# A change to a kernel

A Trainium2 kernel in raw Bass. Each change is traced through the code before it is run; then its result is given, and at the end why.

## The inputs

The reference program's inputs, by name, type and shape:

~~~text
x: float32 [8, 128, 512]
ctx_4096: float32 [8, 128, 512]
L0_ffn_weight: float32 [512, 512]
L0_ffn_bias: float32 [512]
L1_xattn_Wq: float32 [512, 4096]
L1_xattn_bq: float32 [4096]
L1_xattn_Wkv: float32 [512, 2048]
L1_xattn_bkv: float32 [2048]
L1_xattn_Wo: float32 [4096, 512]
L1_xattn_bo: float32 [512]
L1_ffn_W_base: float32 [512, 512]
L1_ffn_b_base: float32 [512]
L1_ffn_W_gate: float32 [8, 512]
L1_ffn_W_thr: float32 [512]
L1_ffn_b_thr: float32 [1]
L1_ffn_A_w: float32 [8, 16, 512]
L1_ffn_B_w: float32 [8, 512, 16]
L2_xattn_Wt: float32 [128, 128]
L2_xattn_Wp: float32 [128, 128]
L2_xattn_Wg: float32 [128, 128]
L2_xattn_Wz: float32 [128, 16]
L2_xattn_gn_w: float32 [128]
L2_xattn_gn_b: float32 [128]
L2_ffn_up: float32 [16, 32, 128]
L2_ffn_down: float32 [16, 128, 32]
L2_ffn_perm: int32 [512]
L3_xattn_Wq: float32 [4096, 512]
L3_xattn_Wk: float32 [1024, 512]
L3_xattn_Wv: float32 [1024, 512]
L3_xattn_Wd: float32 [512, 4096]
L3_ffn_w1: float32 [1376, 512]
L3_ffn_w2: float32 [1376, 512]
L3_ffn_w3: float32 [512, 1376]
~~~

## The kernel

This version passes the check below. Parts that the changes do not touch are left out, as marked.

~~~python
from collections import namedtuple
from contextlib import ExitStack
import numpy as np
import concourse.bass as bass
from concourse import mybir
ALU = mybir.AluOpType
ACT = mybir.ActivationFunctionType
AX = mybir.AxisListType
F32, F32R, I32 = mybir.dt.float32, mybir.dt.float32r, mybir.dt.int32
P = 128
D = 512
K_CH = D // P
N_BATCH = 8
# ... lines 14 to 19 left out
class Steps:
    def __init__(self, sem, names):
        self.sem, self.names, self.at = sem, list(names), 0
    def done(self, instruction, name):
        assert self.names[self.at % len(self.names)] == name, (self.names[self.at % len(self.names)], name)
        self.at += 1
        instruction.then_inc(self.sem, 1)
    def value(self, name, k):
        return k * len(self.names) + (self.names.index(name) + 1)
def both(stage, *more):
    return [(s, j) for j in (0, 1) for s in (stage, *more)]
def hi_lo(t, *index):
    return [t[(slice(None), a) + index] for a in (0, 1)]
def product(pe, out, lhs, rhs, first=True, last=True):
    terms = [(a, b) for l, r in zip(lhs, rhs) for n, a in enumerate(l) for m, b in enumerate(r) if n + m < 2]
    for t, (a, b) in enumerate(terms):
        i = pe.matmul(out, a, b, start=first and t == 0, stop=last and t == len(terms) - 1)
    return i
# ... lines 38 to 51 left out
        self.var, self.rstd, self.tmp = (sb(name + x, [P, 2]) for x in ("_var", "_rstd", "_tmp"))
# ... lines 53 to 100 left out
def sign_shift(bound):
# ... lines 102 to 104 left out
    for i in range(1, 4096):
        s = f(1 + i / 1024)
        low, high = f(s * b), f(s * above)
# ... lines 108 to 113 left out
def wide(t):
# ... lines 115 to 125 left out
class SignedTiles:
# ... lines 127 to 129 left out
    def __init__(self, nc, stack, held, name, codes, first, total):
        self.src, self.dst = codes
        self.first, self.total = first, total
        sb = lambda n, shape, dt=F32: stack.enter_context(nc.sbuf_tensor(name + n, shape, dt))
        sem = lambda n: held.enter_context(nc.semaphore(name + n))
# ... lines 135 to 139 left out
        self.s_in, self.s_scaled, self.s_sign, self.s_step, self.s_coded, self.s_out = (
            sem(n) for n in ("in", "scaled", "sign", "step", "coded", "out"))
# ... lines 142 to 184 left out
class SharedTiles:
    PER = 2
    UNITS = 8
    SIGNS = 14
    def __init__(self, nc, stack, held, name, codes, first, total):
        self.src, self.dst = codes
        self.first, self.total = first, total
        sb = lambda n, shape: stack.enter_context(nc.sbuf_tensor(name + n, shape, F32))
        sem = lambda n: held.enter_context(nc.semaphore(name + n))
# ... lines 194 to 198 left out
        self.s_in, self.s_scaled, self.s_sign, self.s_step, self.s_coded, self.s_out = (
            sem(n) for n in ("in", "scaled", "sign", "step", "coded", "out"))
# ... lines 201 to 243 left out
QUAD = 4
class QuadNorm:
    def __init__(self, sb, name):
        self.stats = sb(name + "_stats", [P, QUAD, 6])
        self.mv = sb(name + "_mean_var", [P, QUAD, 2])
        self.var, self.rstd, self.tmp = (sb(name + x, [P, QUAD]) for x in ("_var", "_rstd", "_tmp"))
    def rates(self, dve, xs):
        for j in range(QUAD):
            dve.bn_stats(self.stats[:, j], xs[j])
        dve.drain()
        self.rates_of_stats(dve)
    def rates_of_stats(self, dve):
        for j in range(QUAD):
            dve.bn_aggr(self.mv[:, j], self.stats[:, j])
        dve.drain()
        dve.tensor_scalar(self.var[:], self.mv[:, :, 1], EPS, None, ALU.add)
        dve.drain()
        inverse_root(dve, self.rstd[:], self.var[:], self.tmp[:])
    def apply(self, dve, out, x, j):
        return dve.tensor_scalar(out, x, self.mv[:, j, 0:1], self.rstd[:, j:j + 1], ALU.subtract, ALU.mult)
# ... lines 264 to 268 left out
        at = next(threads[t], None)
# ... lines 270 to 275 left out
    for at in thread:
        yield time + at
Programs = namedtuple("Programs", "sync gpsimd tensor scalar vector")
def correlation_and_quantized_ffn(nc, held, resid, xnT, w):
    NAMES = ["qa", "qb", "va", "vb", "voa", "vob", "woa", "wob", "icorr", "ieven", "iodd"]
    SPEC = ("va", "vb", "voa", "vob")
    LATER, PITCH = 15.0, 30.0
    PAD = 1500
    START = {"cs": (0.0, PITCH), "spec": (8.0, PITCH), "xs": (9.0, PITCH), "spec2": (11.5, PITCH), "rates1": (0.0, 0), "q": (15.0, PITCH),
# ... lines 285 to 288 left out
    PREPARED = {"dft": -4.0, "w8max": 16.6, "w8row": 16.7, "w8all": 16.8, "w8": 16.9}
    Q = range(QUAD)
    B = range(N_BATCH)
    def at(b, name):
        start, pitch = START[name]
        return start + pitch * (b % QUAD) + LATER * (b // QUAD)
    with ExitStack() as stack:
        sb = lambda name, shape, dt=F32: stack.enter_context(nc.sbuf_tensor("a_" + name, shape, dt))
        sem = lambda name: held.enter_context(nc.semaphore("a_" + name))
        two = lambda name, shape, dt=F32: [sb(f"{name}{t}", shape, dt) for t in (0, 1)]
        xn, xs = two("xn", [P, 2, D]), two("xs", [P, 2, 2, D], F32R)
        w8 = sb("w8", [P, K_CH, D], F32R)
        bias8, ident = sb("bias8", [P, D]), sb("ident", [P, P])
        norm = [QuadNorm(sb, f"norm{t}") for t in (0, 1)]
# ... lines 303 to 314 left out
        neg, wsum, wrec = sb("neg", [P, N_BATCH, 4]), sb("wsum", [P, 4]), sb("wrec", [P, N_BATCH, 4])
        top8, next8, ninth = sb("top8", [P, 4, 8]), sb("next8", [P, 4, 8]), sb("ninth", [P, 4, 8])
        cut, cut2 = sb("cut", [P, 4, P + 8]), sb("cut2", [P, 4, P + 8])
        ctx_in, cs = [ctx_in0, sb("ctx_in1", [P, 2, D])], [cs0, sb("cs1", [P, 2, 2, D], F32R)]
# ... lines 319 to 325 left out
        bank = lambda b, n: ps[:, QUAD * (b // QUAD) + n]
# ... lines 327 to 335 left out
        chunk = lambda c: slice(c * P, (c + 1) * P)
        s_ident, s_dft_in, s_w8_in, s_bias = sem("ident"), sem("dft_in"), sem("w8_in"), sem("bias")
# ... lines 338 to 346 left out
        dve_s = Steps(sem("dve"), ordered(q="prod", top="neg mask", wT="wT", we="we", wo="wo", x1="x1", xT="xT", x2="x2", xnT="xnT"))
        pool_s = Steps(sem("pool"), ordered(cs="cs", xs="xs", prod="psum plow", even="even", wesum="we welow", wosum="wo wolow", xT="x1b"))
        steps = {"pe": pe_s, "act": act_s, "dve": dve_s, "pool": pool_s}
        def waits(eng, b, *names):
            for who, name in names:
                s = steps[who]
                eng.wait_ge(s.sem, s.value((name, b), 0))
# ... lines 354 to 383 left out
                done(pool.tensor_tensor(halves(cs, b)[1], slot(ctx_in, b), halves(cs, b)[0], ALU.subtract), "cs")
                yield at(b, "xs")
                waits(pool, b, ("act", "xs"))
                done(pool.tensor_tensor(halves(xs, b)[1], slot(xn, b), halves(xs, b)[0], ALU.subtract), "xs")
# ... lines 388 to 403 left out
                    done(pool.tensor_tensor(wprod(b, part)[1], t[:, 0], wprod(b, part)[0], ALU.subtract), n + "low")
# ... lines 405 to 410 left out
        def tensor(pe):
# ... lines 412 to 418 left out
            def chain(b):
                done = lambda i, name: pe_s.done(i, (name, b))
                first, j = b // QUAD * QUAD, b % QUAD
                def turn(out, src, *wanted):
                    waits(pe, b, *wanted)
                    for c in range(4):
                        i = pe.transpose(out[:, chunk(c)], src(c), ident[:])
                    return i
# ... lines 427 to 548 left out
        def vector(dve):
# ... lines 550 to 574 left out
            def quad(t):
                n = norm[t]
                def rates():
# ... lines 578 to 591 left out
            def chain(b):
# ... lines 593 to 635 left out
                waits(dve, b, ("pe", "out"), ("act", "xn1"))
# ... lines 637 to 644 left out
                done(dve.scalar_tensor_tensor(x(b), bank(b, 2 + b % 2), w8_scale[:], x(b), ALU.mult, ALU.add), "x2")
# ... lines 646 to 651 left out
        def ready(eng, n):
            waits(eng, QUAD - 1 if n == 0 else N_BATCH - 1, ("dve", "xnT") if n == 3 else ("pe", "out"))
            if n == 2:
                waits(eng, QUAD - 1, ("dve", "xnT"))
    return Programs(sync, gpsimd, tensor, scalar, vector), ready
def grouped_attention(nc, held, T, READ, PITCH, LOWS, tag, resid, xnT, ctxT_dram, w, tables, codes, signed, shared, ready):
    rope = tables is not None
    biased = w.get("bq") is not None
    n_groups, n_heads = w["wq"].shape[0], w["wq"].shape[1]
    units = n_groups * N_BATCH
    scale = float(HEAD_DIM) ** -0.5
    HALF = 4
    TILES = 2
    RAW = 3
    WEIGHTS = [("q", 0), ("q", 1), ("q", 2), ("q", 3), ("k", 0), ("v", 0), ("o", 0), ("o", 1), ("o", 2), ("o", 3)]
    PER = len(WEIGHTS)
    with ExitStack() as stack:
        sb = lambda name, shape, dt=F32: stack.enter_context(nc.sbuf_tensor(tag + name, shape, dt))
        ps = lambda name, shape: stack.enter_context(nc.psum_tensor(tag + name, shape, F32))
        sem = lambda name: held.enter_context(nc.semaphore(tag + name))
# ... lines 672 to 674 left out
        if signed:
            st = SignedTiles(nc, stack, held, tag + "st_", codes, *signed)
        pt = SharedTiles(nc, stack, held, tag + "pt_", codes, *shared)
# ... lines 678 to 681 left out
        raw = sb("raw", [P, RAW, D])
        wq = sb("wq", [P, 2, n_heads, K_CH, P], F32R)
        wk = sb("wk", [P, 2, K_CH, P], F32R)
        with nc.sbuf_tensor(tag + "ctx_pad", [P, K_CH, N_BATCH * P], F32), nc.sbuf_tensor(tag + "ctx_raw", [P, K_CH, N_BATCH * P], F32) as ctx_raw:
# ... lines 686 to 697 stand in the diff
        qT = [sb("qT0", [P, 2, n_heads, HALF, P], F32R), qT1]
        kT0, vv0 = sb("kT0", [P, 2, HALF, P], F32R), sb("vv0", [P, 2, HALF, P], F32R)
        kT, vv = [kT0, sb("kT1", [P, 2, HALF, P], F32R)], [vv0, sb("vv1", [P, 2, HALF, P], F32R)]
# ... lines 701 to 706 stand in the diff
        sums = sb("sums", [P, 2, n_heads])
        recip = sb("recip", [P, 2, n_heads])
        ps_job = ps("ps_job", [P, 2, 512])
        ps_s = ps("ps_s", [P, 2, n_heads, P])
# ... lines 711 to 714 left out
        s_const = sem("const")
        s_raw, act_w, s_w = [sem(f"raw{j}") for j in range(RAW)], sem("act_w"), sem("w")
        pe_s, pe_t, pe_q, pe_kv, pe_o, pe_pv = (sem("pe_" + x) for x in ("s", "t", "q", "kv", "o", "pv"))
        act_vt, pe_vt = sem("act_vt"), sem("pe_vt")
        if biased:
            s_xb, s_bk = sem("xb"), sem("bk")
        act_t, act_e, act_q, act_kv, act_o = (sem("act_" + x) for x in ("t", "e", "q", "kv", "o"))
        dve_m, dve_t, dve_n, dve_q, dve_kv, dve_x, dve_o = (
# ... lines 723 to 757 left out
        EARLY = {-4: -20.0, -3: -18.0, -2: -10.0, -1: -5.0}
        def at(c, x):
            return T + 10.0 * c + x if c >= 0 else T + EARLY[c] + 0.2 * x
# ... lines 761 to 770 left out
        def sync(sp):
            def load(n):
# ... lines 773 to 777 left out
                dst = raw[:, n % RAW] if kind == "o" else raw[:, n % RAW].rearrange("p (k d) -> p k d", k=K_CH)
                sp.dma_start(dst, src).then_inc(s_raw[n % RAW], 16)
            def weights():
# ... lines 781 to 814 left out
        def split_lows(eng):
            for kind, n in SPLITS:
                yield split_at(kind, n) + 0.7
                if kind == "w":
                    high, dst, src = weight_parts(n)
# ... lines 820 to 824 left out
        def gpsimd(pool):
# ... lines 826 to 829 left out
            def low(n):
                high, dst, src = weight_parts(n)
# ... lines 832 to 958 left out
        def scalar(act):
# ... lines 960 to 963 left out
            def weight_high(n):
                dst, _, src = weight_parts(n)
# ... lines 966 to 1051 left out
        def vector(dve):
            def low(dst, src, high, bias=None):
# ... lines 1054 to 1069 left out
            for c in range(-HALF, units + 2):
# ... lines 1071 to 1092 left out
                if jobs_at(c) and rope and i > 1:
                    yield at(c, 2.3)
                    if i == 2:
                        dve.wait_ge(act_kv, kv_before(c))
                        low(kT[nhalf][:, 1], roped[:, (rots - 1) % 2], kT[nhalf][:, 0]).then_inc(dve_kv, 1)
                    else:
                        q_low(q_before(c) - 1, qT[nhalf], roped[:, (rots - 1) % 2], 3)
                if q_jobs(c) and rope:
                    yield at(c, 2.8)
                    if c == -HALF:
                        dve.wait_ge(s_const, 16 * n_const)
# ... lines 1104 to 1106 left out
                if valid(c, 0):
# ... lines 1108 to 1110 left out
                    dve.tensor_tensor(prob[:, c % 2], ps_s[:, c % 2], recip[:, c % 2].unsqueeze(2).broadcast_to([P, n_heads, P]),
                                      ALU.mult).then_inc(dve_n, 1)
                yield at(c, 4.2)
                if values_turn_at(c):
                    dve.wait_ge(act_kv, kv_before(c))
                    low(vv[1 - nhalf][:, 1], four(BANK_V), vv[1 - nhalf][:, 0]).then_inc(dve_kv, 1)
# ... lines 1117 to 1121 left out
                if jobs_at(c) and i == 1 and not rope:
                    dve.wait_ge(act_kv, kv_before(c) + 1)
                    low(kT[nhalf][:, 1], four(BANK_K), kT[nhalf][:, 0], k_bias(c)).then_inc(dve_kv, 1)
# ... lines 1125 to 1134 left out
                if valid(c, 2):
# ... lines 1136 to 1139 left out
                    dve.tensor_tensor(x_b, ps_o[:, c % 2], x_b, ALU.add).then_inc(dve_x, 1)
# ... lines 1141 to 1143 left out
                yield at(c, 9.5)
                if valid(c, 1):
                    dve.wait_ge(act_o, c)
# ... lines 1147 to 1157 stand in the diff
    GATES = E + 1
    NL = E * R + GATES + 1
# ... lines 1160 to 1204 stand in the diff
        xp = [xp0, sb("xp1", [P, 2, 4, QUAD * P], F32R)]
        g_sb = [g_sb0, g_sb1]
# ... lines 1207 to 1216 stand in the diff
        flat = lambda v: v if len(v.shape) == 2 else v.rearrange("p k n -> p (k n)")
        sources = {"wg": (wg, small[:, 2], s_small, 11), "wm": (wm, ps[:, 0, 0:P], s_wm, 0), "wp": (wp, small[:, 3], s_small, 11),
                   "wl": (wl, raw[:, 0, 0:low_cols], s_wide, 3), "wB": (wB, raw[:, 0, low_cols:low_cols + D], s_wide, 3),
                   "up": (up, raw[:, 0, low_cols + D:low_cols + D + up_cols], s_wide, 3), "wb": (wb, raw[:, 1], s_wb, 1),
                   "down": (down, raw[:, 2], s_down, 4)}
        def of(*names):
            return [(n, j) for n in names for j in J]
# ... lines 1224 to 1227 left out
                acted += ([("yT", c - 1)] if h % 4 == 3 and c else []) + [("gelu", h)] + ([("acts", h - 1)] if h else [])
        pe_s = [Steps(sem(f"pe{t}"), [(n, j) for j in J for n in ("g", "y")] + of("t1", "low") + [("hT", 0)] + of("ffn", "p")
                      + [("grp", 0)] + of("y2", "t3", "pick") + ups + [("down", 3)] + of("out", "t4")) for t in (0, 1)]
# ... lines 1231 to 1237 stand in the diff
        steps = {"pe": pe_s, "act": act_s, "dve": dve_s, "pool": pool_s}
        def waits(eng, t, *names):
            for who, name, j in names:
                s = steps[who][t]
                eng.wait_ge(s.sem, s.value((name, j), 0))
        def prepared(eng, name):
            eng.wait_ge(s_split, SPLIT.index(name) + 1)
# ... lines 1245 to 1247 left out
        xs = lambda t, a, j: high_low[t][a][:, j]
        four = lambda v: v.rearrange("p (c t) -> p c t", c=4)
        chunk = lambda c: slice(c * P, (c + 1) * P)
# ... lines 1251 to 1258 stand in the diff
                sp.dma_start(small[16 * g:16 * g + 16, 1, 16 * g:16 * g + 16], w["wz"][g]).then_inc(s_small, 16)
# ... lines 1260 to 1284 stand in the diff
                for j in J:
                    yield at(t, "cs", j)
# ... lines 1287 to 1295 stand in the diff
                    yield at(t, "xs", j)
                    waits(pool, t, ("act", "xs", j))
                    done(pool.tensor_tensor(xs(t, 1, j), xn[t][:, j % 2], xs(t, 0, j), ALU.subtract), ("xs", j))
                    done(pool.tensor_tensor(x[t][j], x[t][j], ctx_in[t][:, j], ALU.add), ("xc", j))
                for h in H:
                    yield at(t, "up", h + 1)
                    waits(pool, t, ("act", "acts", h))
# ... lines 1303 to 1333 stand in the diff
                    if j == 0:
                        prepared(pe, "wl")
                    waits(pe, t, ("dve", "t1", j))
# ... lines 1337 to 1349 stand in the diff
                            [hi_lo(wb, c) for c in range(K_CH)], last=False)
                    waits(pe, t, ("dve", "hT", 0))
                    done(product(pe, bank(t, (j + 1) % 4), [hi_lo(hT[t], j)], [hi_lo(wB)], first=False), ("ffn", j))
                for j in J:
                    yield at(t, "p", j)
                    waits(pe, t, ("pool", "xs", j))
                    done(product(pe, bank(t, j), [hi_lo(wp)], [[xs(t, a, j) for a in (0, 1)]]), ("p", j))
                yield at(t, "grp")
                waits(pe, t, ("dve", "row", 0))
                done(pe.matmul(bank(t, 3)[:, 0:3 * QUAD], group_ones[:], row[t][:].rearrange("p b s -> p (b s)"), start=True, stop=True), ("grp", 0))
                for j in J:
                    if j == 3:
                        yield at(t, "y2", j)
                        waits(pe, t, ("dve", "grp", 0))
                    done(product(pe, bank(t, j), [hi_lo(wm)], [hi_lo(cs[t], j)]), ("y2", j))
                yield from turn("t3", "xn3")
                for c in range(4):
                    yield at(t, "pick", c)
                    if c == 0:
                        pe.wait_ge(s_pick, 1)
                        prepared(pe, "down")
                        waits(pe, t, ("dve", "t3", 3))
                    done(product(pe, bank(t, c), [[pick[:, kc, chunk(c)]] for kc in range(K_CH)],
                                 [[high_low[t][a][:, kc] for a in (0, 1)] for kc in range(K_CH)]), ("pick", c))
                def up_one(h):
                    c, r = divmod(h, 4)
                    rows = slice(32 * r, 32 * r + 32)
                    waits(pe, t, ("dve", "pick", c if h >= 3 else h))
# ... lines 1378 to 1380 left out
                def down_one(c):
                    waits(pe, t, ("pool", "acts", 4 * c + 3), ("dve", "yT", c - 1) if c else ("dve", "pick", 3))
# ... lines 1383 to 1391 left out
                for j in J:
# ... lines 1393 to 1395 left out
                    done(product(pe, bank(t, j), [[xT(t, a, j)[:, c] for a in (0, 1)] for c in range(4)], [[pickT[:, c]] for c in range(4)]), ("out", j))
                yield from turn("t4", "xn4")
            yield from in_order(thread(0), thread(1))
        def scalar(act):
# ... lines 1400 to 1405 stand in the diff
            def thread(t):
                done = act_s[t].done
                def turned(name):
# ... lines 1409 to 1412 left out
                for j in J:
                    yield at(t, "cs", j)
                    act.wait_ge(s_ctx[t], 16)
                    done(act.copy(cs[t][:, 0, j], ctx_in[t][:, j]), ("cs", j))
# ... lines 1417 to 1434 stand in the diff
                    waits(act, t, ("dve", "xn2", j))
                    done(act.copy(xs(t, 0, j), xn[t][:, j % 2]), ("xs", j))
                for j in J:
# ... lines 1438 to 1440 left out
                    waits(act, t, ("pe", "y2", j))
                    done(act.activation(bank(t, j), bank(t, j), ACT.Identity, bias=g_b[t][:, j:j + 1], scale=g_a[t][:, j:j + 1]), ("yn", j))
                yield from turned("t3")
                for c in range(4):
                    yield at(t, "pick", c)
                    waits(act, t, ("pe", "pick", c))
                    done(act.copy(xp[t][:, 0, c], bank(t, c)), ("pick", c))
                def gelu(h):
                    waits(act, t, ("pe", "up", h))
# ... lines 1450 to 1452 left out
                def high(h):
                    waits(act, t, ("act", "gelu", h))
                    if h >= 4:
                        waits(act, t, ("pe", "down", h // 4 - 1))
                    done(act.copy(acts[t][:, 0, h % 4], act_f[t][:, h % 4]), ("acts", h))
                def y_high(c):
                    waits(act, t, ("pe", "down", c))
# ... lines 1460 to 1469 left out
                yield at(t, "down", 3)
                y_high(3)
                yield from turned("t4")
# ... lines 1473 to 1480 stand in the diff
                dve.drain()
                for c in range(K_CH):
                    dve.tensor_scalar(pick[:, c], perm_row[:], iota_col[:, c:c + 1], None, ALU.is_equal)
                    i = dve.tensor_scalar(pickT[:, c], iota_row[:], perm_col[:, c:c + 1], None, ALU.is_equal)
                i.then_inc(s_pick, 1)
            def prepare():
                for name in PREPARED:
# ... lines 1488 to 1493 stand in the diff
                    dve.tensor_tensor(flat(dst[:, 1]), src, flat(dst[:, 0]), ALU.subtract).then_inc(s_split, 1)
            def thread(t):
                done = dve_s[t].done
                def apply(name, j):
                    done(norm[t].apply(dve, xn[t][:, j % 2], x[t][j], j), (name, j))
                def low(name, j):
                    waits(dve, t, ("act", name, j))
                    done(dve.tensor_tensor(xT(t, 1, j), four(bank(t, j)), xT(t, 0, j), ALU.subtract), (name, j))
                def turned(made, name, ready):
# ... lines 1503 to 1505 left out
                    for j in J:
                        yield at(t, name, j)
                        if j < 2:
                            waits(dve, t, ("pe", name, j))
# ... lines 1510 to 1525 stand in the diff
                dve.drain()
                dve.tensor_copy(row[t][:, :, 1], ymv[t][:, :, 0])
                dve.tensor_tensor(row[t][:, :, 2], ymv[t][:, :, 0], ymv[t][:, :, 0], ALU.mult)
# ... lines 1529 to 1532 left out
                waits(dve, t, ("pe", "low", 3))
# ... lines 1534 to 1537 left out
                waits(dve, t, ("act", "gates", 0))
# ... lines 1539 to 1555 left out
                dve.reciprocal(wsum[t][:], wsum[t][:])
                dve.drain()
                dve.scalar_tensor_tensor(weights[t][:], weights[t][:], 2.0, wide(wsum[t][:], E), ALU.mult, ALU.mult)
# ... lines 1559 to 1565 stand in the diff
                    yield at(t, "ffn", j)
                    waits(dve, t, ("pe", "ffn", j), ("pool", "xb", j))
                    done(dve.tensor_tensor(x[t][j], bank(t, (j + 1) % 4), x[t][j], ALU.add), ("x1", j))
# ... lines 1569 to 1573 left out
                for j in (2, 3):
                    yield at(t, "xs", j)
                    waits(dve, t, ("act", "xs", j - 2), ("pool", "xs", j - 2))
# ... lines 1577 to 1582 left out
                done(dve.tensor_copy(gtmp[t][:], row[t][:, :, 0]), ("row", 0))
                yield at(t, "grp")
                waits(dve, t, ("pe", "grp", 0))
                done(dve.tensor_copy(grp[t][:].rearrange("p b s -> p (b s)"), bank(t, 3)[:, 0:3 * QUAD]), ("grp", 0))
# ... lines 1587 to 1609 left out
                    done(dve.tensor_tensor(x[t][j], bank(t, j), x[t][j], ALU.add), ("x2", j))
# ... lines 1611 to 1617 left out
                    done(dve.tensor_tensor(xp[t][:, 1, c], bank(t, c), xp[t][:, 0, c], ALU.subtract), ("pick", c))
# ... lines 1619 to 1635 left out
def swiglu(nc, held, resid, xnT, scratch, ident_dram, out, codes, signed, shared, before):
    w1d, w2d, w3d = scratch
    HID = w1d.shape[0]
    NH = (HID + P - 1) // P
    HALF = 4
    TOK = HALF * P
    rows = [min(P, HID - P * c) for c in range(NH)]
# ... lines 1643 to 1657 left out
    with ExitStack() as stack:
        sb = lambda name, shape, dt=F32: stack.enter_context(nc.sbuf_tensor("e_" + name, shape, dt))
        sem = lambda name: held.enter_context(nc.semaphore("e_" + name))
# ... lines 1661 to 1664 left out
        ident = sb("ident", [P, P])
        norm = [QuadNorm(sb, f"norm{t}") for t in (0, 1)]
        ps = stack.enter_context(nc.psum_tensor("e_ps", [P, 8, 512], F32))
        with ExitStack() as once:
            st = SignedTiles(nc, once, held, "e_st_", codes, *signed)
            pt = SharedTiles(nc, once, held, "e_pt_", codes, *shared)
            xn_ring = once.enter_context(nc.sbuf_tensor("e_xn", [P, HALF, D], F32))
            xn = lambda b: xn_ring[:, b % HALF]
        w3 = sb("w3", [P, 2, NH, D], F32R)
        s_in, s_id, s_turn, s_high, s_low = [sem(f"in{i}") for i in range(SLOTS)], sem("id"), sem("turn"), sem("high"), sem("low")
        s_xn, s_pair, s_silu, s_hid, s_hhigh, s_hlow = (sem(n) for n in ("xn", "pair", "silu", "hid", "hhigh", "hlow"))
        s_down, s_x, s_out = sem("down"), sem("x"), sem("out")
# ... lines 1677 to 1688 left out
            return n if kind == "w" else 2 * NH + n
        def pair(c, half):
            return (2 * c + half) % PAIRS
# ... lines 1692 to 1698 stand in the diff
                if at >= SLOTS:
                    last = ("w", at - SLOTS) if at - SLOTS < 2 * NH else ("rest", at - SLOTS - 2 * NH)
                    sp.wait_ge(s_turn, turn_index[last] + 1)
                if kind == "w":
                    c = n // 2
                    sp.dma_start(nat[0:rows[c], at % SLOTS], (w1d, w2d)[n % 2][c * P:c * P + rows[c], :]).then_inc(s_in[at % SLOTS], 16)
                else:
                    sp.dma_start(nat[:, at % SLOTS].rearrange("p (q h) -> p q h", q=4)[:, :, 0:rows[n]],
                                 w3d.rearrange("(q p) h -> p q h", p=P)[:, :, n * P:n * P + rows[n]]).then_inc(s_in[at % SLOTS], 16)
            def weights():
# ... lines 1709 to 1726 left out
            for b in range(N_BATCH):
                sp.wait_ge(s_x, b + 1)
                sp.dma_start(out[b], resid[:, b]).then_inc(s_out, 16)
            sp.wait_ge(s_out, 16 * N_BATCH)
# ... lines 1731 to 1735 left out
        def tensor(pe):
# ... lines 1737 to 1758 left out
            def gates():
# ... lines 1760 to 1769 left out
            def downs():
                for b in range(N_BATCH):
# ... lines 1772 to 1778 left out
                    product(pe, ps[:, b % (2 * PAIRS)], [[hs[0:rows[c], a, c, half, j * P:(j + 1) * P] for a in (0, 1)] for c in range(NH)],
                            [[w3[0:rows[c], a, c] for a in (0, 1)] for c in range(NH)]).then_inc(s_down, 1)
            yield from in_order(turns(), gates(), downs())
        def scalar(act):
            def turns():
                for t, (at, kind, n) in enumerate(jobs):
# ... lines 1785 to 1788 left out
                    if kind == "rest" and n == 0:
                        act.wait_ge(s_turn, 1 + max(turn_index["x", b] for b in range(N_BATCH)))
                        act.wait_ge(st.s_out, 16 * st.total)
                        act.wait_ge(pt.s_out, 16 * pt.total)
                    dst, src = views(kind, n, 0)
                    act.copy(dst, src).then_inc(s_high, 1)
            def hidden():
                for k, (c, half) in enumerate(order):
# ... lines 1797 to 1804 left out
                    act.copy(hs[0:r, 0, c, half], hid[0:r, k % 2]).then_inc(s_hhigh, 1)
# ... lines 1806 to 1815 left out
            yield from in_order(turns(), hidden(), signed_tiles(), shared_tiles())
        def vector(dve):
            def norms():
# ... lines 1819 to 1825 stand in the diff
                        yield token_at(b) if half else 6.5
                        if half:
                            dve.wait_ge(s_turn, 1 + turn_index["x", j])
                        norm[half].apply(dve, xn(b), resid[:, b], j).then_inc(s_xn, 1)
            def turns():
                for t, (at, kind, n) in enumerate(jobs):
                    yield at
                    dve.wait_ge(s_high, t + 1)
                    dst, src = views(kind, n, 1)
                    dve.tensor_tensor(dst, src, views(kind, n, 0)[0], ALU.subtract).then_inc(s_low, 1)
# ... lines 1836 to 1859 left out
            def results():
                for b in range(N_BATCH):
                    yield REST + 0.9 * NH + DOWN * (b + 1)
                    dve.wait_ge(s_down, b + 1)
                    dve.tensor_tensor(resid[:, b], ps[:, b % (2 * PAIRS)], resid[:, b], ALU.add).then_inc(s_x, 1)
            yield from in_order(norms(), turns(), hidden(), signed_tiles(), shared_tiles(), results())
    return Programs(sync, gpsimd, tensor, scalar, vector)
def four_layers(nc, w, out):
    scratch = nc.dram_tensor("dequantized", w["quantized"].shape, F32, kind="Internal").ap()
# ... lines 1869 to 1876 stand in the diff
        xnT = stack.enter_context(nc.sbuf_tensor("xnT", [P, 2, K_CH, N_BATCH * P], F32R))
        a, a_ready = correlation_and_quantized_ffn(nc, stack, resid, xnT, w["layer0"])
        b, b_over = grouped_attention(nc, stack, B_AT, B_AT - 43.0, 2.0, "gpsimd", "b_", resid, xnT, w["ctxT"], w["gqa1"], None, codes, (0, 13), (13, 8), a_ready)
# ... lines 1880 to 1903 left out
def kernel(**inputs):
    import concourse.bacc as _bacc
    from concourse.bass_utils import run_bass_kernel_spmd as _run
    I = {name: np.asarray(a) for name, a in inputs.items()}
# ... lines 1908 to 1926 left out
    perm = I["L2_ffn_perm"]
# ... lines 1928 to 1957 left out
    pick = lambda *names: {n.rstrip("13"): d[n] for n in names}
# ... lines 1959 to 1967 left out
~~~

## The check

Each version is built for the chip and then run in the instruction-level simulator with its race detector on. The run must end, and the outputs must be finite and agree with the reference within bounds. A version can fail by a data race, a semaphore race, a deadlock, NaN or inf, wrong values, a read of memory that it has not written, or a refusal by the build. The simulator fills memory that was never written with NaN and refuses most reads of bytes that still belong to an earlier tile. The race detector takes semaphore waits and drains, with what follows from them, as order. Queue order serves between TensorE's matmuls and transposes, except in the row-tile case below; on another engine it does not order a compute instruction's write after an earlier compute instruction's read, whatever the distance. It also counts as data races, when nothing orders them, two engines on one PSUM bank and 32-partition quadrant, reads included; two matmuls from different row tiles of one tiling mode into one bank and quadrant; and two Pool instructions in which different Q7 cores both read or both write the same 16 partitions, the cores being counted from each operand's start partition. A wait on an engine's compute instruction covers its earlier compute instructions. Most reads of SBUF or PSUM bytes last written under another tensor's name are refused, padding included.

## Change 1, to the kernel above

~~~diff
--- before.py
+++ after.py
@@ -686,12 +686,8 @@
             pass
         ctxT = sb("ctxT", [P, 2, K_CH, N_BATCH * P], F32R)
         wv = sb("wv", [P, 2, K_CH, P], F32R)
-        ident = sb("ident", [P, P])
-        if biased:
-            bq = sb("bq", [P, n_groups * n_heads])
-            bk = sb("bk", [P, n_groups])
-            bv = sb("bv", [P, n_groups])
         if rope:
+            ident = sb("ident", [P, P])
             cosT = sb("cosT", [P, P])
             sinT = sb("sinT", [P, P])
             mask = sb("mask", [P, P])
@@ -701,6 +697,11 @@
         with nc.sbuf_tensor(tag + "wo_pad", [P, 15, D], F32), nc.sbuf_tensor(tag + "bo", [P, D], F32) as bo:
             pass
         wo = sb("wo", [P, 2, 2, n_heads, D], F32R)
+        if biased:
+            ident = sb("ident", [P, P])
+            bq = sb("bq", [P, n_groups * n_heads])
+            bk = sb("bk", [P, n_groups])
+            bv = sb("bv", [P, n_groups])
         v_cols = sb("v_cols", [P, HALF, P])
         prob = sb("prob", [P, 2, n_heads, P])
         negmax = sb("negmax", [P, 2, n_heads])
@@ -1147,11 +1148,22 @@
                     low(oT[:, 1], ps_v[:], oT[:, 0], v_bias(c)).then_inc(dve_o, 1)
                 if c >= 0 and c % pt.UNITS == 0 and c // pt.UNITS < pt.total:
                     pt.scale(dve, c // pt.UNITS)
-        def over(eng):
-            eng.wait_ge(dve_x, units)
-            eng.wait_ge(pt.s_out, 16 * pt.total)
-            if signed:
-                eng.wait_ge(st.s_out, 16 * st.total)
+        def over(eng, n):
+            if n < 2:
+                eng.wait_ge(s_w, PER * n_groups)
+                eng.wait_ge(dve_q, n_heads * n_groups * 2)
+                eng.wait_ge(dve_kv, n_groups * 4)
+            if n == 1:
+                eng.wait_ge(pe_pv, units - HALF)
+            if n == 2:
+                eng.wait_ge(dve_x, units - HALF)
+            if n == 3:
+                eng.wait_ge(dve_n, units)
+            if n == 4:
+                eng.wait_ge(dve_x, units)
+                eng.wait_ge(pt.s_out, 16 * pt.total)
+                if signed:
+                    eng.wait_ge(st.s_out, 16 * st.total)
     return Programs(sync, gpsimd, tensor, scalar, vector), over
 def expert_group_and_permuted_ffn(nc, held, T, resid, xnT, w, before):
     E, R = 8, 16
@@ -1160,45 +1172,48 @@
     H2 = 16
     J = range(QUAD)
     H = range(H2)
-    LATER = 52.0
-    START = {"cs": (0, 0.5), "g": (3, 1.5), "t1": (9, 1.0), "low": (13, 1.4), "gates": (19, 0), "hT": (26, 0), "ffn": (27, 3.6),
-             "norm2": (42, 0), "xs": (47, 1.3), "p": (51, 0.9), "grp": (55, 0), "y2": (58, 0.8), "x2": (58.2, 0.8), "norm3": (62, 0),
-             "t3": (67, 1.0), "pick": (71, 2.0), "up": (80, 1.5), "down": (90.5, 6.0), "out": (112, 2.0), "norm4": (121, 0), "t4": (126, 1.0)}
-    PREPARED = {"wg": -2, "wm": -1, "wp": 0, "wl": 6, "wB": 6.5, "up": 7, "tables": 7.5, "wb": 14, "down": 24}
-    SPLIT = [n for n in PREPARED if n != "tables"]
+    LATER = 54.0
+    START = {"cs": (-14, 0.5), "g": (-11, 1.5), "rates": (-6, 0), "t1": (5, 2.2), "low": (13.5, 1.4), "gates": (20, 0), "hT": (27, 0),
+             "ffn": (41, 3.6), "norm2": (56, 0), "xs": (61, 1.3), "p": (65, 0.9), "grp": (69, 0), "y2": (72, 0.8), "x2": (72.2, 0.8),
+             "norm3": (76, 0), "t3": (81, 1.0), "pick": (85, 2.0), "up": (94, 1.5), "down": (104.5, 6.0), "out": (126, 2.0),
+             "norm4": (135, 0), "t4": (140, 1.0)}
+    PREPARED = {"wg": -13, "wm": -12.5, "wp": -12, "thr": -7, "wl": -4, "wB": 38.5, "wb": 38.8, "up": 39.1, "down": 39.4, "tables": 45}
+    EARLY, RAW, OVER = -19.0, -14.5, 37.6
+    SPLIT = [n for n in PREPARED if n not in ("thr", "tables")]
     def at(t, name, j=0):
         start, pitch = START[name]
-        return T + start + pitch * j + LATER * t
+        return T + start + pitch * j + t * (LATER - (8.0 if start > 40 else 0.0))
     with ExitStack() as stack:
         sb = lambda name, shape, dt=F32: stack.enter_context(nc.sbuf_tensor("c_" + name, shape, dt))
         sem = lambda name: held.enter_context(nc.semaphore("c_" + name))
         two = lambda name, shape, dt=F32: [sb(f"{name}{t}", shape, dt) for t in (0, 1)]
+        def vectors(t):
+            of = lambda name, *shape: sb(f"{name}{t}", [P, QUAD, *shape])
+            return (of("gmax", 1), of("den", 2), of("weights", E), of("wsum", 1), of("wzero", 1), of("z", GATES), of("row", 3), of("grp", 3),
+                    of("ystats", 6), of("ymv", 2), of("gvar"), of("grstd"), of("gtmp"), of("g_a"), of("g_b"), QuadNorm(sb, f"norm{t}"),
+                    sb(f"ident{t}", [P, P]))
         xn1 = sb("xn1", [P, 2, D])
         pickT = sb("pickT", [P, K_CH, D], F32R)
-        group_ones, ident = sb("group_ones", [P, P]), sb("ident", [P, P])
-        gn_w, gn_b, thr_b = sb("gn_w", [P, 1]), sb("gn_b", [P, 1]), sb("thr_b", [P, 1])
+        group_ones = sb("group_ones", [P, P])
+        gn_w, gn_b = sb("gn_w", [P, 1]), sb("gn_b", [P, 1])
         bias_b = sb("bias_b", [P, D])
         iota_col, perm_col_i, perm_col = sb("iota_col", [P, K_CH]), sb("perm_col_i", [P, K_CH], I32), sb("perm_col", [P, K_CH])
-        gmax, den, weights, wsum, wzero = (two(n, [P, QUAD, m]) for n, m in
-                                           (("gmax", 1), ("den", 2), ("weights", E), ("wsum", 1), ("wzero", 1)))
-        z = two("z", [P, QUAD, GATES])
-        row, grp = two("row", [P, QUAD, 3]), two("grp", [P, QUAD, 3])
-        ystats, ymv = two("ystats", [P, QUAD, 6]), two("ymv", [P, QUAD, 2])
-        gvar, grstd, gtmp, g_a, g_b = (two(n, [P, QUAD]) for n in ("gvar", "grstd", "gtmp", "g_a", "g_b"))
-        norm = [QuadNorm(sb, f"norm{t}") for t in (0, 1)]
+        vectors1 = vectors(1)
         down = sb("down", [P, 2, H2, P], F32R)
         up = sb("up", [P, 2, 4, P], F32R)
         wB = sb("wB", [P, 2, D], F32R)
         wb = sb("wb", [P, 2, K_CH, D], F32R)
+        vectors0, thr_b = vectors(0), sb("thr_b", [P, 1])
         wl = sb("wl", [P, 2, K_CH, NL], F32R)
         wp, wg, wm = sb("wp", [P, 2, P], F32R), sb("wg", [P, 2, P], F32R), sb("wm", [P, 2, P], F32R)
         cs0, ctx_in0 = sb("cs0", [P, 2, QUAD, D], F32R), sb("ctx_in0", [P, QUAD, D])
         xn = [sb("xn0", [P, 2, D]), xn1]
+        with nc.sbuf_tensor("c_small", [P, 4, P], F32) as small:
+            pass
         g_sb0 = sb("g_sb0", [P, QUAD, D])
         with ExitStack() as once:
             tmp = lambda name, shape, dt=F32: once.enter_context(nc.sbuf_tensor("c_" + name, shape, dt))
             raw = tmp("raw", [P, 3, 2048])
-            small = tmp("small", [P, 4, P])
             iota_row, perm_row_i, perm_row = tmp("iota_row", [P, D]), tmp("perm_row_i", [P, D], I32), tmp("perm_row", [P, D])
         xp0 = sb("xp0", [P, 2, 4, QUAD * P], F32R)
         g_sb1 = sb("g_sb1", [P, QUAD, D])
@@ -1207,10 +1222,11 @@
         pick = sb("pick", [P, K_CH, D], F32R)
         cs, ctx_in = [cs0, sb("cs1", [P, 2, QUAD, D], F32R)], [ctx_in0, sb("ctx_in1", [P, QUAD, D])]
         acts, act_f = cs, ctx_in
+        gmax, den, weights, wsum, wzero, z, row, grp, ystats, ymv, gvar, grstd, gtmp, g_a, g_b, norm, ident = zip(vectors0, vectors1)
         ps = stack.enter_context(nc.psum_tensor("c_ps", [P, 8, 512], F32))
         hw = [a[:, 0].rearrange("p (j n) -> p j n", j=QUAD) for a in xn]
         hT = [a[:, :, 0].rearrange("p a (j n) -> p a j n", j=QUAD) for a in xp]
-        s_small, s_wide, s_wb, s_down, s_rows, s_const = (sem(n) for n in ("small", "wide", "wb_in", "down_in", "rows", "const"))
+        s_small, s_early, s_wide, s_wb, s_down, s_rows, s_const = (sem(n) for n in ("small", "early", "wide", "wb_in", "down_in", "rows", "const"))
         s_zero, s_wm, s_high, s_split, s_pick = (sem(n) for n in ("zero", "product", "high", "split", "pick"))
         s_ctx = [sem(f"ctx{t}") for t in (0, 1)]
         low_cols, up_cols = K_CH * NL, 4 * P
@@ -1231,7 +1247,7 @@
         act_s = [Steps(sem(f"act{t}"), of("cs", "g", "t1") + [("gates", 0), ("hT", 0)] + of("xs", "yn", "t3", "pick")
                        + acted + [("acts", 15), ("yT", 3)] + of("t4")) for t in (0, 1)]
         turned_order = lambda n, m: [(n, 0), (n, 1), (n, 2), (m, 0), (n, 3), (m, 1), (m, 2), (m, 3)]
-        dve_s = [Steps(sem(f"dve{t}"), [("xn1", 0), ("xn1", 1)] + of("y") + turned_order("xn1", "t1")[2:] + [("z", 0), ("hw", 0), ("hT", 0)]
+        dve_s = [Steps(sem(f"dve{t}"), of("y") + [("xn1", 0), ("xn1", 1)] + turned_order("xn1", "t1")[2:] + [("z", 0), ("hw", 0), ("hT", 0)]
                        + of("x1", "xn2", "p") + [("row", 0), ("grp", 0), ("affine", 0)]
                        + of("x2") + turned_order("xn3", "t3") + of("pick", "yT", "x3") + turned_order("xn4", "t4")) for t in (0, 1)]
         pool_s = [Steps(sem(f"pool{t}"), of("cs", "xb") + [(n, j) for j in J for n in ("xs", "xc")] + [("acts", h) for h in H]) for t in (0, 1)]
@@ -1251,8 +1267,8 @@
         bank = lambda t, n: ps[:, QUAD * t + n]
         banks = lambda t: ps[:, QUAD * t:QUAD * (t + 1)]
         def sync(sp):
-            yield T - 12.0
-            before(sp)
+            yield T + EARLY
+            before(sp, 0)
             sp.dma_start(small[:, 0], w["wt"]).then_inc(s_small, 16)
             sp.wait_ge(s_zero, 1)
             for g in range(8):
@@ -1260,25 +1276,33 @@
             sp.dma_start(small[:, 2], w["wg"]).then_inc(s_small, 16)
             sp.dma_start(small[:, 3], w["wp"]).then_inc(s_small, 16)
             sp.dma_start(ctx_in[0][:], w["ctx"][0:QUAD].rearrange("b p d -> p b d")).then_inc(s_ctx[0], 16)
-            for dst, src in ((ident, w["ident"]), (group_ones, w["group_ones"]), (gn_w, w["gn_w"]), (gn_b, w["gn_b"]),
-                             (thr_b, w["thr_b"].broadcast_to([P, 1])), (bias_b, w["bias_b"].broadcast_to([P, D]))):
-                sp.dma_start(dst[:], src).then_inc(s_const, 16)
+            sp.dma_start(ident[0][:], w["ident"]).then_inc(s_early, 16)
+            sp.dma_start(thr_b[:], w["thr_b"].broadcast_to([P, 1])).then_inc(s_early, 16)
+            yield T + RAW
+            before(sp, 1)
             sp.dma_start(raw[:, 0, 0:low_cols], w["wl"]).then_inc(s_wide, 16)
             sp.dma_start(raw[:, 0, low_cols:low_cols + D], w["wB"]).then_inc(s_wide, 16)
             sp.dma_start(raw[:, 0, low_cols + D:low_cols + D + up_cols], w["up"]).then_inc(s_wide, 16)
             sp.dma_start(raw[:, 1], w["wb"]).then_inc(s_wb, 16)
-            for dst, src in ((iota_row, w["iota"].broadcast_to([P, D])), (iota_col, w["iota_col"]),
-                             (perm_row_i, w["perm"].broadcast_to([P, D])), (perm_col_i, w["perm_col"])):
-                sp.dma_start(dst[:], src).then_inc(s_rows, 16)
             sp.wait_ge(s_zero, 2)
             for r in range(4):
                 sp.dma_start(raw[:, 2].rearrange("p (c r m) -> p c r m", c=4, r=4)[:, :, r, 32 * r:32 * r + 32],
                              w["down"][:, :, r]).then_inc(s_down, 16)
+            yield T + OVER
+            before(sp, 4)
             sp.dma_start(ctx_in[1][:], w["ctx"][QUAD:2 * QUAD].rearrange("b p d -> p b d")).then_inc(s_ctx[1], 16)
+            for dst, src in ((ident[1], w["ident"]), (group_ones, w["group_ones"]), (gn_w, w["gn_w"]), (gn_b, w["gn_b"]),
+                             (bias_b, w["bias_b"].broadcast_to([P, D]))):
+                sp.dma_start(dst[:], src).then_inc(s_const, 16)
+            for dst, src in ((iota_row, w["iota"].broadcast_to([P, D])), (iota_col, w["iota_col"]),
+                             (perm_row_i, w["perm"].broadcast_to([P, D])), (perm_col_i, w["perm_col"])):
+                sp.dma_start(dst[:], src).then_inc(s_rows, 16)
         def gpsimd(pool):
-            yield T - 12.0
-            before(pool)
+            yield T + EARLY
+            before(pool, 0)
             pool.memset(small[:, 1], 0.0).then_inc(s_zero, 1)
+            yield T + RAW
+            before(pool, 1)
             pool.memset(raw[:, 2], 0.0).then_inc(s_zero, 1)
             def thread(t):
                 done = pool_s[t].done
@@ -1287,9 +1311,9 @@
                     waits(pool, t, ("act", "cs", j))
                     done(pool.tensor_tensor(cs[t][:, 1, j], ctx_in[t][:, j], cs[t][:, 0, j], ALU.subtract), ("cs", j))
                 for j in J:
-                    yield at(t, "t1", j)
+                    yield at(t, "ffn") - 0.5
                     if j == 0:
-                        pool.wait_ge(s_const, 16 * 6)
+                        pool.wait_ge(s_const, 16 * 5)
                     waits(pool, t, ("dve", "xn1", j))
                     done(pool.tensor_tensor(x[t][j], x[t][j], bias_b[:], ALU.add), ("xb", j))
                 for j in J:
@@ -1303,31 +1327,39 @@
                     done(pool.tensor_tensor(acts[t][:, 1, h % 4], act_f[t][:, h % 4], acts[t][:, 0, h % 4], ALU.subtract), ("acts", h))
             yield from in_order(thread(0), thread(1))
         def tensor(pe):
-            yield T - 1.5
+            yield T + PREPARED["wm"] - 0.5
+            before(pe, 0)
             pe.wait_ge(s_small, 16 * 11)
             pe.matmul(ps[:, 0, 0:P], small[:, 0], small[:, 1], start=True, stop=True).then_inc(s_wm, 1)
             def thread(t):
                 done = pe_s[t].done
-                def turn(name, made, *before):
+                def turn(name, made, *wanted):
                     for j in J:
                         yield at(t, name, j)
-                        waits(pe, t, ("dve", made, j), *before)
+                        waits(pe, t, ("dve", made, j), *wanted)
+                        if (t, name, j) == (0, "t1", 2):
+                            before(pe, 3)
                         for c in range(4):
-                            i = pe.transpose(bank(t, j)[:, chunk(c)], xn[t][:, j % 2, chunk(c)], ident[:])
+                            i = pe.transpose(bank(t, j)[:, chunk(c)], xn[t][:, j % 2, chunk(c)], ident[t][:])
                         done(i, (name, j))
                 for j in J:
                     yield at(t, "g", j)
                     if j == 0:
                         prepared(pe, "wm")
+                        if t:
+                            before(pe, 4)
                     waits(pe, t, ("pool", "cs", j))
-                    if j >= 2:
-                        waits(pe, t, ("act", "g", j - 2))
-                    done(product(pe, bank(t, j % 2), [hi_lo(wg)], [hi_lo(cs[t], j)]), ("g", j))
-                    if j >= 2:
-                        waits(pe, t, ("dve", "y", j - 2))
-                    done(product(pe, bank(t, 2 + j % 2), [hi_lo(wm)], [hi_lo(cs[t], j)]), ("y", j))
+                    if j:
+                        waits(pe, t, ("act", "g", j - 1))
+                    done(product(pe, bank(t, 0), [hi_lo(wg)], [hi_lo(cs[t], j)]), ("g", j))
+                    if j:
+                        waits(pe, t, ("dve", "y", j - 1))
+                    done(product(pe, bank(t, 1), [hi_lo(wm)], [hi_lo(cs[t], j)]), ("y", j))
                 yield at(t, "t1")
-                pe.wait_ge(s_const, 16 * 6)
+                if t == 0:
+                    pe.wait_ge(s_early, 16 * 2)
+                else:
+                    pe.wait_ge(s_const, 16 * 5)
                 yield from turn("t1", "xn1", ("act", "g", 3), ("dve", "y", 3))
                 for j in J:
                     yield at(t, "low", j)
@@ -1337,13 +1369,14 @@
                     done(product(pe, bank(t, j)[:, 0:NL], [[xT(t, a, j)[:, c] for a in (0, 1)] for c in range(K_CH)],
                                  [hi_lo(wl, c) for c in range(K_CH)]), ("low", j))
                 yield at(t, "hT")
-                prepared(pe, "wb")
                 waits(pe, t, ("dve", "hw", 0))
                 for j in J:
-                    i = pe.transpose(bank(t, 0)[:, chunk(j)], hw[t][:, j], ident[:])
+                    i = pe.transpose(bank(t, 0)[:, chunk(j)], hw[t][:, j], ident[t][:])
                 done(i, ("hT", 0))
                 for j in J:
                     yield at(t, "ffn", j)
+                    if j == 0:
+                        prepared(pe, "wb")
                     if j == 3:
                         waits(pe, t, ("dve", "hT", 0))
                     product(pe, bank(t, (j + 1) % 4), [[xT(t, a, j)[:, c] for a in (0, 1)] for c in range(K_CH)],
@@ -1400,6 +1433,8 @@
             def prepare():
                 for name in SPLIT:
                     yield T + PREPARED[name]
+                    if name == "wB":
+                        before(act, 4)
                     dst, src, came, n = sources[name]
                     act.wait_ge(came, 16 * n if n else 1)
                     act.copy(flat(dst[:, 0]), src).then_inc(s_high, 1)
@@ -1417,18 +1452,18 @@
                 for j in J:
                     yield at(t, "g", j)
                     waits(act, t, ("pe", "g", j))
-                    if t == 1 and j == 0:
-                        prepared(act, "down")
-                    done(act.copy(g_sb[t][:, j], bank(t, j % 2)), ("g", j))
+                    if j == 0:
+                        prepared(act, "down" if t else "wp")
+                    done(act.copy(g_sb[t][:, j], bank(t, 0)), ("g", j))
                 yield from turned("t1")
                 yield at(t, "gates")
                 waits(act, t, ("dve", "z", 0))
                 done(act.activation(z[t][:], z[t][:], ACT.Exp), ("gates", 0))
                 yield at(t, "hT")
                 waits(act, t, ("pe", "hT", 0))
-                if t == 0:
+                prepared(act, "wl")
+                if t:
                     act.wait_ge(s_pick, 1)
-                prepared(act, "down" if t else "wp")
                 done(act.copy(hT[t][:, 0], four(bank(t, 0))), ("hT", 0))
                 for j in J:
                     yield at(t, "xs", j)
@@ -1473,8 +1508,6 @@
             yield from in_order(prepare(), thread(0), thread(1))
         def vector(dve):
             def tables():
-                dve.wait_ge(s_const, 16 * 6)
-                dve.tensor_scalar(thr_b[:], thr_b[:], -1.0, None, ALU.mult)
                 dve.wait_ge(s_rows, 16 * 4)
                 dve.tensor_copy(perm_row[:], perm_row_i[:])
                 dve.tensor_copy(perm_col[:], perm_col_i[:])
@@ -1488,6 +1521,10 @@
                     yield T + PREPARED[name] + 0.1
                     if name == "tables":
                         tables()
+                        continue
+                    if name == "thr":
+                        dve.wait_ge(s_early, 16 * 2)
+                        dve.tensor_scalar(thr_b[:], thr_b[:], -1.0, None, ALU.mult)
                         continue
                     dst, src, _, _ = sources[name]
                     dve.wait_ge(s_high, SPLIT.index(name) + 1)
@@ -1510,16 +1547,15 @@
                             apply(made, j + 2)
                         low(name, j)
                 wide = lambda v, n: v.broadcast_to([P, QUAD, n])
-                yield at(t, "cs") - 6
-                if t == 0:
-                    before(dve)
+                for j in J:
+                    yield at(t, "g", j)
+                    waits(dve, t, ("pe", "y", j))
+                    done(dve.bn_stats(ystats[t][:, j], bank(t, 1)), ("y", j))
+                yield at(t, "rates")
+                before(dve, 4 if t else 2)
                 norm[t].rates(dve, x[t])
                 for j in (0, 1):
                     apply("xn1", j)
-                for j in J:
-                    yield at(t, "g", j)
-                    waits(dve, t, ("pe", "y", j))
-                    done(dve.bn_stats(ystats[t][:, j], bank(t, 2 + j % 2)), ("y", j))
                 yield from turned("xn1", "t1", 2)
                 for j in J:
                     dve.bn_aggr(ymv[t][:, j], ystats[t][:, j])
@@ -1559,7 +1595,8 @@
                 dve.drain()
                 done(dve.tensor_tensor(hw[t].rearrange("p j (e r) -> p j e r", e=E), ps_low[:, :, 0:E * R].rearrange("p j (e r) -> p j e r", e=E),
                                        weights[t][:].unsqueeze(3).broadcast_to([P, QUAD, E, R]), ALU.mult), ("hw", 0))
-                yield at(t, "hT")
+                yield at(t, "ffn") - 1.0
+                prepared(dve, "wb")
                 waits(dve, t, ("act", "hT", 0))
                 done(dve.tensor_tensor(hT[t][:, 1], four(bank(t, 0)), hT[t][:, 0], ALU.subtract), ("hT", 0))
                 for j in J:
@@ -1692,7 +1729,7 @@
         order = [(c, half) for c in range(NH) for half in (0, 1)]
         def sync(sp):
             yield 0
-            before(sp)
+            before(sp, 4)
             sp.dma_start(ident[:], ident_dram).then_inc(s_id, 16)
             def load(kind, n):
                 at = loaded(kind, n)
@@ -1819,7 +1856,7 @@
                 for half in (0, 1):
                     yield 0 if half == 0 else 8.0
                     if half == 0:
-                        before(dve)
+                        before(dve, 4)
                     norm[half].rates(dve, [resid[:, HALF * half + j] for j in range(HALF)])
                     for j in range(HALF):
                         b = HALF * half + j
@@ -1869,8 +1906,8 @@
     codes = (w["quantized"], scratch)
     w3 = scratch[2 * HIDDEN:3 * HIDDEN].rearrange("a b -> (a b)").rearrange("(d h) -> d h", d=D)
     B_AT = 186.0
-    C_AT = B_AT + 672.0
-    D_AT = C_AT + 193.0
+    C_AT = B_AT + 625.0
+    D_AT = C_AT + 202.0
     E_AT = D_AT + 662.0
     with ExitStack() as stack:
         resid = stack.enter_context(nc.sbuf_tensor("resid", [P, N_BATCH, D], F32))
~~~

### Trace

1. Hunks in order.
- b (grouped attention): `ident`, `bq`, `bk`, `bv` move behind `wo` when biased; `ident` stays at its old place when rope.
- b: `over(eng, n)` gets levels 0 to 4 on `s_w`, `dve_q`, `dve_kv`, `pe_pv`, `dve_x`, `dve_n`, `pt.s_out`, `st.s_out`.
- c (expert group): new `START`, `PREPARED`, `SPLIT`; per-thread `vectors(t)` with two `ident`s; `small` under `g_sb0`; new `s_early`.
- c: `dve_s` puts `y` before `xn1`; sync is cut into `EARLY`, `RAW`, `OVER`, gpsimd into `EARLY` and `RAW`.
- c, PE: g goes to bank 0 and y to bank 1; levels 0, 3, 4 are waited on; `prepared("wb")` moves to ffn.
- c, act and dve: hT guards change, `thr` leaves `tables`, `before(dve, 4 if t else 2)`.
- swiglu: two calls become `before(..., 4)`. `C_AT` becomes B_AT+625, `D_AT` C_AT+202.

2. Names. `ident` in b exists only under `rope` or `biased`. Phase b has `None` tables, so it needs `bq` in `gqa1`. The `kernel` lines that fill it are left out, so this stays slightly open. `zip(vectors0, vectors1)` yields 17 pairs against 17 names: gmax, den, weights, wsum, wzero, z, row, grp, ystats, ymv, gvar, grstd, gtmp, g_a, g_b, norm, ident. Indexing by `t` works. The parameter of `turn` is renamed `wanted`, so `before(pe, 3)` reaches the outer function.

3. Space in c. Large tensors: xn1 4096, pickT 8192, down 16384, up 4096, wB 4096, wb 16384, wl 2·4·138·4 = 4416, wp/wg/wm 3072, cs0 16384, ctx_in0 8192, xn0 4096, g_sb0 8192, xp0 16384, g_sb1 8192, xp1 16384, pick 8192, cs1 16384, ctx_in1 8192, together 171328. Two vector sets of 1344 give 2688, other small ones 2620. With resid 16384 and xnT 32768 the sum is 225788, before padding. The partition has 229376 active bytes. The earlier version was only 512 bytes smaller and built, so a 16 KiB scratch cannot be reserved here. The remaining 3588 bytes cover 32-byte padding of some forty small tensors. The temporaries total 24576+6144, less than xp0+g_sb1+xp1.

4. Level 0 against its bytes. Early writes reach from `vectors0` (offset about 57208 after xnT) to the end of `g_sb0` (about 103000), roughly 45.8 KB. In b, raw 6144, wq 16384, wk 4096, ctxT 32768 and wv 4096 make 63488 contiguous bytes, all dead once every weight is split and q, k, v are complete. Counts: q gives 4 heads × 2 halves per group, matching `n_heads * n_groups * 2`; kv gives 2 × 2 per group, matching `n_groups * 4`. The start of b's raw depends on the sizes of st and pt and the place of `qT1`, which are left out.

5. Level 1. c's `raw` is 3·2048·4 = 24576 bytes. Behind `wv` in b stand qT0 16384, kT0 4096, vv0 4096, also 24576. `pe_pv >= units - HALF` means that units up to units−5 have finished their PV product. The last four units use index 1 of each pair, so the index 0 buffers are free. If g_sb0 ends no later than wv, raw ends no later than vv0. The moved `ident` and biases would otherwise sit between. This agrees with the design, though the base offset is unseen.

6. `small` under `g_sb0`. Does act's `g` overwrite a source still in use? g for j=0 writes g_sb0's first 2 KiB. Act first runs `prepared(act, "wp")`, `s_split >= 3`, so wg, wm and wp are split by act and dve; the PE product of small 0 and 1 precedes wm. `s_small` still totals 1+8+1+1 = 11.

7. hT[0] over `raw`. `hT[t] = xp[t][:, :, 0]`: half 0 covers bytes 0 to 2048 of xp0, half 1 bytes 8192 to 10240. The first lies within wl's raw columns (552·4 = 2208 bytes), guarded by `prepared(act, "wl")`. wB's source begins at 2208 and is untouched. The second lies in `raw[:, 1]`, the wb source, guarded by `prepared(dve, "wb")` before the subtract. Dve emits the wb split at T+38.9 and this wait at T+40, so it does not wait on a later instruction of its own. For t=1 hT lies in xp1, over iota and perm rows: act waits `s_pick`. g_sb1 over `raw[:, 2]` waits for `down`.

8. PSUM. The wm matmul, g and y of thread 0 use banks 0 and 1, which are b's `ps_job`; level 0 finishes the jobs. g at j waits `("act","g",j-1)`, y at j waits `("dve","y",j-1)`; g at j=0 waits `prepared(pe,"wm")`, so dve's read of bank 0 is over. Transposes t1 0 and 1 wait act g 3 and dve y 3. t1 2 enters bank 2, b's `ps_s` (2·4·128 fp32 = banks 2 and 3), after `dve_n >= units`, the last normalising read. Bank 3 follows on the same PE queue. Thread 1 in banks 4 to 7 waits level 4.

9. Deadlock. With 64 units (group count taken as 8, which fits the 625), T is b's 625. Level 2 on dve is at 619 and needs unit 59's `dve_x`, made in loop 61, between 614.2 and 619.5; the yield before it is left out. Placed after 9.0 it would make dve wait on itself. Level 3: dve's low for t1 2 stands at 634.4, while `dve_n` of unit 63 is emitted before `at(63, 4.2)` = 634.2, so it comes first. Level 1 at 610.5: PV of unit 59 is needed by dve at 609.5. Level 4 on act at 663.5: last `dve_x` is in loop 65, below 659.5.

10. Step counters and resid. Vector code emits y 0–3, xn1 0, 1, then the `[2:]` part of the turned order, matching the list. `rates` for thread 0 reads batches 0–3 after all but the last four units; the last four are the second half. Thread 1 takes level 4. Pool's xb waits xn1 j, behind bn_stats. xnT's reuse by t1 is behind level 0 through PE.

11. Split order. New order is wg, wm, wp, wl, wB, wb, up, down. `prepared("wb")` covers wB; `up` is needed only after `prepared("down")` at pick. Act's copy of wB takes level 4 and dve follows through `s_high`. The early `ident[0]` and `thr_b` have `s_early` = 32; `thr` is negated at T−6.9, and drains in `rates` separate it from its use. `s_const` has five loads, waited as 80; `s_rows` four.

12. Weighing. No printed line yields a fault. The riskiest new access is act and dve writing hT[0] over `raw`, closed by `prepared(act, "wl")` and `prepared(dve, "wb")`. What stays open is the unseen base offset of b's buffers against `vectors0` and `g_sb0` (a race if short) and the unseen yield of `dve_x`. The matched sizes, 24576 on both sides, suggest care. A pass is forecast.

Verdict before the run: it passes the check (chance of passing: 75 in 100).

### Result

The version passed the check.

## Why change 1 passed

A near version failed with a data race:

~~~text
RaceCondition: Single-core race (core 0)
READ(resid) without proper synchronization with prior op WRITE(resid) which is DVE instruction #1184, but this READ is only synchronized with DVE instructions through #1183.
Prior Instruction I-19528 : DVE TensorTensor wait:S[b_pe_o]>=60 out=[dt.float32@resid_set+1536:[[4096, 128], [1, 512]]] in=[dt.float32@b_ps_o_set+512:[[1024, 128], [1, 512]], dt.float32@resid_set+1536:[[4096, 128], [1, 512]]] op=AluOpType.add  update:S[b_dve_x]++1
Current Instruction I-19536 : DVE BNStats out=[dt.float32@c_norm0_stats_set+18:[[24, 128], [1, 6]]] in=[dt.float32@resid_set+1536:[[4096, 128], [1, 512]]] 
~~~

From that version to this one (the hunks that bear on the fault; 10 others are left out):

~~~diff
--- before.py
+++ after.py
@@ -1157,6 +1157,8 @@
                 eng.wait_ge(pe_pv, units - HALF)
             if n == 2:
+                eng.wait_ge(dve_x, units - HALF)
+            if n == 3:
                 eng.wait_ge(dve_n, units)
-            if n == 3:
+            if n == 4:
                 eng.wait_ge(dve_x, units)
                 eng.wait_ge(pt.s_out, 16 * pt.total)
@@ -1548,6 +1553,5 @@
                     done(dve.bn_stats(ystats[t][:, j], bank(t, 1)), ("y", j))
                 yield at(t, "rates")
-                if t:
-                    before(dve, 3)
+                before(dve, 4 if t else 2)
                 norm[t].rates(dve, x[t])
                 for j in (0, 1):
~~~

The easiest break is the early `norm[t].rates(dve, x[t])`. At T-6, thread 0 runs `dve.bn_stats(self.stats[:, j], xs[j])` on resid batches 0 to 3, while b is still at work. b's last write of batch 3 is unit 59's `dve.tensor_tensor(x_b, ps_o[:, c % 2], x_b, ALU.add).then_inc(dve_x, 1)`.

Here `before(dve, 4 if t else 2)` with `eng.wait_ge(dve_x, units - HALF)` waits for 60 increments, so it includes that add. Units 60 to 63 write batches 4 to 7, and thread 1 takes level 4.

The near version had only `if t: before(dve, 3)`, so thread 0 had no wait that counts up to unit 59's add. Its message names the pair: the add with `wait:S[b_pe_o]>=60` writing `resid_set+1536` (batch 3), and the BNStats reading the same address, synchronized only through #1183. Both are on DVE. The message counts this queue order as no order for a read after a write. The VectorE page of the Trainium skill says likewise that the DRAIN does not make a same-engine read-after-write safe. It measured that between consecutive instructions, and one intervening instruction removed the stale read; here the BNStats of batches 0 to 2 stand between the pair.

Two other reuses are closed by printed waits. hT[0] over `raw` waits for `prepared(act, "wl")` and `prepared(dve, "wb")`, and t1 in bank 2 waits for `before(pe, 3)`.

On a chip. No chip run of this version is shown, and a pass in the simulator leaves that open.

The trace in hindsight. The forecast was right. Step 10 decided it: rates on batches 0–3 run "after all but the last four units". Step 12 nevertheless ranked hT[0] over `raw` as riskiest, while the near run broke at the rates.

Step 7 is false in "hT lies in xp1, over iota and perm rows". The two halves of hT[1] cover bytes 0–2048 and 8192–10240 of xp1. Of the temporaries that meets only `iota_row`; the perm rows lie at 2048–6144. The `s_pick` wait covers it either way.

The pass settles, for the checker, the doubts resting on left-out lines: `bq` in `gqa1`, b's base offset, and the unseen yield before unit 59's `dve_x`. The other recounted sums hold, 225788 bytes among them.

To carry over. When a phase is started before the previous one ends, check for each early read, even on the engine that made the last write, that a semaphore wait counts up to that write or, on that same engine, that an explicit drain stands between.
